# A change to a kernel

A Trainium2 kernel in Tile for eight cores. Each change is traced through the code before it is run; then its result is given, and at the end why.

## The inputs

From the reference program:

~~~python
kernel_name = 'mk_adj_preln_d2_adj_r2_1492f6'
_drawn_inputs = setup_float32
def setup_float32(seed: int=0):
    np.random.seed(seed)
    _w = jnp.asarray
    def _rec_inputs():
        import jax
        import jax.numpy as jnp
        _gk = jax.random.key(0)
        x = -0.0005207 + 1.001 * jax.random.normal(jax.random.fold_in(_gk, 1), (8192, 128), jnp.float32)
        _a = jax.random.bernoulli(jax.random.fold_in(_gk, 2), 0.000244141, (8192, 8192))
        _a = jnp.logical_or(_a, jnp.swapaxes(_a, -1, -2))
        _a = jnp.logical_or(_a, jnp.eye(8192, dtype=bool))
        _af = _a.astype(jnp.float32)
        adj = _af
        return (x, adj)
    x, adj = _rec_inputs()
    def _L0_gnn_setup():
        import jax, jax.numpy as jnp
        import numpy as np
        NEG_INF = -9000000000000000.0
        ALPHA = 0.2
        key = jax.random.key(0)
        ks = jax.random.split(key, 8)
        N, F = (4096, 128)
        h = jax.random.normal(ks[0], (N, F), dtype=jnp.float32)
        adj = jax.random.randint(ks[1], (N, N), 0, 2).astype(jnp.float32)
        W = jax.random.normal(ks[2], (F, F), dtype=jnp.float32) * 0.05
        a = jax.random.normal(ks[3], (2 * F, 1), dtype=jnp.float32) * 0.05
        w_ih = jax.random.normal(ks[4], (3 * F, F), dtype=jnp.float32) * 0.05
        w_hh = jax.random.normal(ks[5], (3 * F, F), dtype=jnp.float32) * 0.05
        b_ih = jax.random.normal(ks[6], (3 * F,), dtype=jnp.float32) * 0.05
        b_hh = jax.random.normal(ks[7], (3 * F,), dtype=jnp.float32) * 0.05
        return {'h': h, 'adj': adj, 'W': W, 'a': a, 'w_ih': w_ih, 'w_hh': w_hh, 'b_ih': b_ih, 'b_hh': b_hh}
    _L0_gnn_all = _L0_gnn_setup()
    _L0_gnn_in = {k: v for k, v in _L0_gnn_all.items() if k in ('W', 'a', 'w_ih', 'w_hh', 'b_ih', 'b_hh')}
    del _L0_gnn_all
    def _L1_gnn_setup():
        import jax, jax.numpy as jnp
        import numpy as np
        N_NODES = 8192
        D_FEAT = 128
        key = jax.random.key(0)
        k1, k2, k3 = jax.random.split(key, 3)
        x = jax.random.normal(k1, (N_NODES, D_FEAT), dtype=jnp.float32)
        adj_matrix = jax.random.uniform(k2, (N_NODES, N_NODES), dtype=jnp.float32) / N_NODES
        W = jax.random.normal(k3, (D_FEAT, D_FEAT), dtype=jnp.float32) / np.sqrt(D_FEAT)
        b = jnp.zeros((D_FEAT,), dtype=jnp.float32)
        return {'x': x, 'adj_matrix': adj_matrix, 'W': W, 'b': b}
    _L1_gnn_all = _L1_gnn_setup()
    _L1_gnn_in = {k: v for k, v in _L1_gnn_all.items() if k in ('W', 'b')}
    del _L1_gnn_all
    return {'x': x, 'adj': adj, 'L0_gnn_W': _L0_gnn_in['W'], 'L0_gnn_a': _L0_gnn_in['a'], 'L0_gnn_w_ih': _L0_gnn_in['w_ih'], 'L0_gnn_w_hh': _L0_gnn_in['w_hh'], 'L0_gnn_b_ih': _L0_gnn_in['b_ih'], 'L0_gnn_b_hh': _L0_gnn_in['b_hh'], 'L1_gnn_W': _L1_gnn_in['W'], 'L1_gnn_b': _L1_gnn_in['b']}
def setup_float32(seed=0):
    import zlib
    import numpy as np
    out = dict(_drawn_inputs(seed))
    spreads = {'L1_gnn_b': (0.0, 0.1)}
    factors = {'L0_gnn_a': 8.0, 'L0_gnn_b_hh': 4.693}
    for name, (base, spread) in spreads.items():
        noise = np.random.default_rng([zlib.crc32(name.encode()), seed]).standard_normal(out[name].shape)
        drawn = base * np.exp(spread * noise) if base else spread * noise
        out[name] = jnp.asarray(drawn.astype(out[name].dtype))
    for name, factor in factors.items():
        out[name] = (out[name] * factor).astype(out[name].dtype)
    return out
def setup_inputs():
    return {k: jnp.asarray(v).astype(jnp.bfloat16) for k, v in setup_float32(0).items()}
~~~

## The kernel

This version passes the check below.

~~~python
from concourse import mybir
import concourse.bass as bass
NC_ALL = ("core_a", "core_b", "hbm")
GROUPS = [list(range(8))]
A = mybir.AluOpType
F = mybir.ActivationFunctionType
BF = mybir.dt.bfloat16
F32 = mybir.dt.float32
I32 = mybir.dt.int32
ET = mybir.EngineType
AG = "R p f -> S p R f"
PW = 132
LIM = 36.0
LEAD = 8
def input_shard_spec():
    return {"x": (NC_ALL, None), "adj": (NC_ALL, None)}
def kernel(tc, ins, outs):
    with tc.manual_schedule(engines={ET.PE, ET.Activation, ET.DVE, ET.Pool, ET.SP}):
        body(tc, ins, outs)
def body(tc, ins, outs):
    nc = tc.nc
    out = outs[0]
    V, S, P, G = nc.vector, nc.scalar, nc.tensor, nc.gpsimd
    adj = ins["adj"].rearrange("(h p t) c -> h p t c", h=2, p=128, t=4)
    with tc.sbuf_pool(name="cst", bufs=1) as cst, \
            tc.sbuf_pool(name="stg", bufs=3) as stg, \
            tc.sbuf_pool(name="wrk", bufs=1) as wrk, \
            tc.sbuf_pool(name="xp", bufs=4) as xp, \
            tc.sbuf_pool(name="mp", bufs=2) as mp, \
            tc.sbuf_pool(name="tp", bufs=1) as tpool, \
            tc.psum_pool(name="pt", bufs=2) as ppt, \
            tc.psum_pool(name="pa", bufs=1) as ppa, \
            tc.psum_pool(name="pm", bufs=2) as ppm:
        def misc(name):
            return ppm.tile([128, 512], F32, name=name, tag="misc")
        order = [(hj, R) for hj in range(2) for R in range(8)]
        chs, pTs, Ts, Xs = {}, {}, {}, {}
        def load(n):
            if n >= 32:
                return
            h, (hj, R) = n // 16, order[n % 16]
            ch = stg.tile([128, 4, 512], BF, name="ch")
            chs[n] = ch
            c0 = R * 1024 + hj * 512
            nc.sync.dma_start(out=ch[:], in_=adj[h][:, :, c0:c0 + 512])
        def trans(n):
            pT = ppt.tile([128, 4, 512], BF, name="pT")
            pTs[n] = pT
            for tj in range(4):
                for t in range(4):
                    P.transpose(pT[:, tj, t * 128:(t + 1) * 128], chs[n][:, t, tj:tj + 509:4], ident[:])
        def evac(n, eng="act"):
            T = tpool.tile([128, 4, 512], BF, name=f"T{n}", tag=f"T{n}")
            Ts[n // 16, order[n % 16]] = T
            if eng == "act":
                S.activation(T[:], pTs[n][:], F.Copy)
            else:
                V.tensor_scalar(out=T[:].rearrange("p a b -> p (a b)").bitcast(I32), in0=pTs[n][:].rearrange("p a b -> p (a b)").bitcast(I32),
                                scalar1=0, scalar2=None, op0=A.bitwise_or)
        def front(n):
            if n < 32:
                trans(n)
                evac(n)
                load(n + 3)
        Ms = {}
        WHOLE = (15, 31)
        def mask(n):
            T = Ts[n // 16, order[n % 16]]
            M = tpool.tile([128, 4, 512], BF, name=f"M{n}", tag=f"T{24 + n}") if n < 6 else mp.tile([128, 4, 512], BF, name="M")
            V.tensor_scalar(out=M[:], in0=T[:], scalar1=0.0, scalar2=None, op0=A.is_gt)
            Ms[n] = M
        def weigh(n):
            h, (hj, R) = n // 16, order[n % 16]
            X = xp.tile([128, 4, 512], BF, name="X")
            Xs[n] = X
            if n not in Ms:
                mask(n)
            M = Ms[n]
            for tj in (2, 3, 0, 1):
                c = R * 4 + tj
                V.tensor_scalar(out=X[:, tj, :], in0=rho[:, h, :], scalar1=rall[:, hj, c:c + 1], scalar2=1.0, op0=A.mult, op1=A.max)
                if tj == 3 and n not in WHOLE:
                    G.tensor_tensor(out=X[:, 2:4, :], in0=X[:, 2:4, :], in1=M[:, 2:4, :], op=A.mult)
            w = 4 if n in WHOLE else 2
            V.tensor_tensor(out=X[:, 0:w, :], in0=X[:, 0:w, :], in1=M[:, 0:w, :], op=A.mult)
        accs = {}
        def mm(n, tjs):
            if not 0 <= n < 32:
                return
            h, (hj, R) = n // 16, order[n % 16]
            for tj in tjs:
                for t in range(4):
                    P.matmul(accs[h][:, t // 2, (t % 2) * PW:(t % 2) * PW + 129],
                             lhsT=Xs[n][:, tj, t * 128:(t + 1) * 128],
                             rhs=whv[:, hj, R, tj, 0:129],
                             start=(n % 16 == 0 and tj == 0 and t % 2 == 0), stop=(n % 16 == 15 and tj == 3),
                             skip_group_check=True)
        xt = cst.tile([128, 2, 4, 128], BF, name="xt")
        xv = ins["x"].rearrange("(h p t) d -> h p t d", h=2, p=128, t=4)
        nc.sync.dma_start(out=xt[:, 0], in_=xv[0])
        wnat0 = cst.tile([128, 128], BF, name="wnat0")
        wnat = tpool.tile([128, 8, 128], BF, name="wnat", tag="T30")
        nc.scalar.dma_start(out=wnat0[:], in_=ins["L0_gnn_W"][:, :])
        avec = cst.tile([128, 2], BF, name="avec")
        nc.scalar.dma_start(out=avec[:], in_=ins["L0_gnn_a"].rearrange("(k f) o -> f (k o)", k=2))
        nc.sync.dma_start(out=xt[:, 1], in_=xv[1])
        for n in range(3):
            load(n)
        idf = cst.tile([128, 128], F32, name="idf")
        V.memset(idf[:], 0.0)
        G.affine_select(out=idf[:], in_=idf[:], pattern=[[-1, 128]], compare_op=A.not_equal, fill=1.0, base=0, channel_multiplier=1)
        nhalf = cst.tile([128, 8], F32, name="nhalf")
        V.memset(nhalf[:], -0.5)
        ones2 = cst.tile([2, 128], BF, name="ones2")
        V.memset(ones2[:], 1.0)
        bias = cst.tile([2, 512], BF, name="bias")
        V.memset(bias[:], 0.0)
        pays = [cst.tile([128, 4, PW], BF, name=f"pay{hj}") for hj in range(2)]
        for p in pays:
            V.memset(p[:, :, 129], 0.0)
        ident = cst.tile([128, 128], BF, name="ident")
        V.tensor_copy(ident[:], idf[:])
        b1row = cst.tile([1, 128], BF, name="b1row")
        wh = cst.tile([128, 2, 8, 4 * PW], BF, name="wh")
        whv = wh[:].rearrange("p h r (k f) -> p h r k f", f=PW)
        def stats(src, ntile, pre):
            st = wrk.tile([128, ntile, 6], F32, name=pre + "st")
            for k in range(ntile):
                V.bn_stats(out=st[:, k, :], in_=src(k))
            return stats_b(st, ntile, pre)
        def stats_a(h):
            st = wrk.tile([128, 4, 6], F32, name=f"a{h}st")
            for k in range(4):
                V.bn_stats(out=st[:, k, :], in_=xt[:, h, k, :])
            return st, 4, f"a{h}"
        def stats_b(st, ntile, pre):
            mv = wrk.tile([128, ntile, 2], F32, name=pre + "mv")
            rs = wrk.tile([128, ntile], F32, name=pre + "rs")
            for k in range(ntile):
                V.bn_aggr(out=mv[:, k, :], in_=st[:, k, :])
            V.tensor_scalar(out=rs[:], in0=mv[:, :, 1], scalar1=1e-5, scalar2=None, op0=A.add)
            G.tensor_tensor(out=rs[:], in0=rs[:], in1=nhalf[:, 0:ntile], op=A.pow)
            return mv, rs
        xf = xt[:].rearrange("p h t d -> p (h t) d")
        hn = cst.tile([128, 8, 128], BF, name="hn")
        hT = cst.tile([128, 8, 128], BF, name="hT")
        wT = cst.tile([128, 8, 128], BF, name="wT")
        wmat = cst.tile([128, 130], BF, name="wmat")
        wsb = cst.tile([128, 128], BF, name="wsb")
        rho = cst.tile([128, 2, 512], BF, name="rho")
        rall = cst.tile([128, 2, 32], F32, name="rall")
        dl = cst.tile([128, 2, 4], F32, name="dl")
        def norm(h, mv, rs):
            for t in range(4):
                V.tensor_scalar(out=hn[:, 4 * h + t, :], in0=xf[:, 4 * h + t, :], scalar1=mv[:, t, 0:1], scalar2=rs[:, t:t + 1], op0=A.subtract, op1=A.mult)
        def flip(h):
            px = misc("px")
            pv = px[:, 0:256].bitcast(BF).rearrange("p (k i) -> p k i", k=4)
            for t in range(4):
                P.transpose(pv[:, t, :], hn[:, 4 * h + t, :], ident[:])
            V.tensor_scalar(out=hT[:, 4 * h:4 * h + 4, :], in0=pv, scalar1=0.0, scalar2=None, op0=A.max)
        def project(hj):
            pay = pays[hj]
            pwh = ppa.tile([128, 2, 512], F32, name="pwh", tag="acc")
            for t in range(4):
                P.matmul(pwh[:, t // 2, (t % 2) * 130:(t % 2) * 130 + 130], lhsT=hT[:, 4 * hj + t, :], rhs=wmat[:], start=t % 2 == 0, stop=True, skip_group_check=True)
            v = pwh[:, :, 0:260].rearrange("p b (k f) -> p b k f", f=130)
            pv = pay[:].rearrange("p (b k) f -> p b k f", b=2)
            dv = dl[:, hj, :].rearrange("p (b k) -> p b k", b=2)
            V.tensor_scalar(out=dv, in0=v[:, :, :, 129], scalar1=-LIM, scalar2=LIM, op0=A.max, op1=A.min)
            S.activation(dv, dv, F.Exp, scale=0.2)
            V.tensor_copy(pv[:, :, :, 130], v[:, :, :, 129])
            V.tensor_tensor(out=pv[:, :, :, 131], in0=v[:, :, :, 129], in1=pv[:, :, :, 130], op=A.subtract)
            V.tensor_copy(pay[:, :, 128], dl[:, hj, :])
            for b in range(2):
                V.tensor_tensor(out=pv[:, b, :, 0:128], in0=v[:, b, :, 0:128], in1=dv[:, b, :].unsqueeze(2).to_broadcast([128, 2, 128]), op=A.mult)
        def rows(h):
            pr = misc("pr")
            P.matmul(pr[:], lhsT=wsb[:], rhs=hT[:, 4 * h:4 * h + 4, :], start=True, stop=True)
            S.activation(rho[:, h, :], pr[:], F.Exp, scale=0.8)
            V.tensor_scalar(out=rho[:, h, :], in0=rho[:, h, :], scalar1=3.2e12, scalar2=None, op0=A.min)
        def cols(hj):
            whc = wh[:, hj].rearrange("p r (k f) -> p (r k) f", f=PW)
            V.tensor_tensor(out=rall[:, hj, :], in0=whc[:, :, 130], in1=whc[:, :, 131], op=A.add)
            V.tensor_scalar(out=rall[:, hj, :], in0=rall[:, hj, :], scalar1=-LIM, scalar2=LIM, op0=A.max, op1=A.min)
            S.activation(rall[:, hj, :], rall[:, hj, :], F.Exp, scale=0.8)
        pw = misc("pw")
        pwv = pw[:].bitcast(BF).rearrange("p (k i) -> p k i", k=8)
        P.transpose(pwv[:, 0, :], wnat0[:], ident[:])
        S.copy(wT[:, 0, :], pwv[:, 0, :])
        stt0 = stats_a(0)
        mv0, rs0 = stats_b(*stt0)
        V.tensor_copy(wmat[:, 0:128], wnat0[:])
        pwa = misc("pwa")
        P.matmul(pwa[:, 0:2], lhsT=wT[:, 0, :], rhs=avec[:], start=True, stop=True)
        S.copy(wmat[:, 128:130], pwa[:, 0:2])
        S.copy(wsb[:], pwa[:, 0:1].to_broadcast([128, 128]))
        stt1 = stats_a(1)
        norm(0, mv0, rs0)
        mv1, rs1 = stats_b(*stt1)
        flip(0)
        trans(0)
        evac(0)
        load(3)
        project(0)
        norm(1, mv1, rs1)
        flip(1)
        with tc.collective(replica_groups=GROUPS, shared_outs=[wh[:, 0], wh[:, 1]], sems=2) as cc:
            for hj in range(2):
                if hj == 1:
                    project(1)
                inc = cc.remote_dma_broadcast_einops(wh[:, hj], pays[hj][:].rearrange("p k f -> p (k f)"), remote_sem=cc.sems[hj], repeat=AG)
                cc.wait_inc(cc.sems[hj], inc, acquire=[wh[:, hj]])
        rows(0)
        for n in (1, 2):
            trans(n)
            evac(n)
            load(n + 3)
        mask(0)
        trans(3)
        evac(3, "dve")
        load(6)
        mask(1)
        V.tensor_scalar(out=hn[:], in0=hn[:], scalar1=0.0, scalar2=None, op0=A.max)
        trans(4)
        evac(4)
        load(7)
        mask(2)
        trans(5)
        evac(5, "dve")
        load(8)
        cols(0)
        rows(1)
        for n in (3, 5, 4):
            mask(n)
        front(6)
        front(7)
        b_ih = ins["L0_gnn_b_ih"].rearrange("(o n) -> o n", o=1)
        b_hh = ins["L0_gnn_b_hh"].rearrange("(o n) -> o n", o=1)
        w1T = wT[:, 1, :]
        wihT = wT[:, 2:5, :].rearrange("p g e -> p (g e)")
        whhT = wT[:, 5:8, :].rearrange("p g e -> p (g e)")
        b1b = cst.tile([128, 128], F32, name="b1b")
        def late_loads():
            nc.sync.dma_start(out=wnat[:, 1, :], in_=ins["L1_gnn_W"][:, :])
            nc.sync.dma_start(out=wnat[:, 2:5, :], in_=ins["L0_gnn_w_ih"].rearrange("(g e) f -> e g f", g=3))
            nc.sync.dma_start(out=wnat[:, 5:8, :], in_=ins["L0_gnn_w_hh"].rearrange("(g e) f -> e g f", g=3))
            nc.sync.dma_start(out=bias[0:1, 0:384], in_=b_ih)
            nc.sync.dma_start(out=bias[1:2, 0:256], in_=b_hh[:, 0:256])
            nc.sync.dma_start(out=bias[1:2, 384:512], in_=b_hh[:, 256:384])
            nc.sync.dma_start(out=b1row[:], in_=ins["L1_gnn_b"].rearrange("(o n) -> o n", o=1))
        def late_weights():
            pw = misc("pw2")
            pwv = pw[:].bitcast(BF).rearrange("p (k i) -> p k i", k=8)
            for k in range(1, 8):
                P.transpose(pwv[:, k, :], wnat[:, k, :], ident[:])
            S.copy(wT[:, 1:8, :], pwv[:, 1:8, :])
            pb1 = misc("pb1")
            P.matmul(pb1[:, 0:128], lhsT=ones2[0:1, :], rhs=b1row[:], start=True, stop=True)
            S.copy(b1b[:], pb1[:, 0:128])
        h2all = {}
        st8 = {}
        def t_norm(h):
            acc = accs[h]
            rden = wrk.tile([128, 2, 2], F32, name="rden")
            hp = wrk.tile([128, 4, 128], BF, name="hp")
            for b in range(2):
                av = acc[:, b, 0:2 * PW].rearrange("p (t f) -> p t f", f=PW)
                V.reciprocal(rden[:, b, :], av[:, :, 128])
                V.tensor_tensor(out=hp[:, 2 * b:2 * b + 2, :], in0=av[:, :, 0:128], in1=rden[:, b, :].unsqueeze(2).to_broadcast([128, 2, 128]), op=A.mult)
            st8["hp"] = hp
            st8["hpT"] = wrk.tile([128, 4, 128], BF, name="hpT")
            st8["gT"] = wrk.tile([128, 4, 128], BF, name="gT")
            for b in range(2):
                st8["rz", b] = wrk.tile([128, 2, 256], BF, name=f"rz{b}")
                st8["q", b] = wrk.tile([128, 2, 128], F32, name=f"q{b}")
                st8["n", b] = wrk.tile([128, 2, 128], BF, name=f"n{b}")
                st8["g", b] = wrk.tile([128, 2, 128], BF, name=f"g{b}")
                st8["h2", b] = wrk.tile([128, 2, 128], BF, name=f"h2_{b}")
        def t_hpT(h, b):
            if ("php", h) not in st8:
                php = misc("php")
                st8["php", h] = php[:, 0:256].bitcast(BF).rearrange("p (k i) -> p k i", k=4)
            phv = st8["php", h]
            for t in (2 * b, 2 * b + 1):
                P.transpose(phv[:, t, :], st8["hp"][:, t, :], ident[:])
            S.copy(st8["hpT"][:, 2 * b:2 * b + 2, :], phv[:, 2 * b:2 * b + 2, :])
        def t_gates_pre(h, o, k):
            P.matmul(o, lhsT=ones2[:], rhs=bias[:], start=True, stop=False, skip_group_check=True)
            P.matmul(o[:, 0:256], lhsT=hT[:, 4 * h + k, :], rhs=whhT[:, 0:256], start=False, stop=False, skip_group_check=True)
            P.matmul(o[:, 384:512], lhsT=hT[:, 4 * h + k, :], rhs=whhT[:, 256:384], start=False, stop=False, skip_group_check=True)
        def t_gates(o, k):
            P.matmul(o[:, 0:384], lhsT=st8["hpT"][:, k, :], rhs=wihT, start=False, stop=True, skip_group_check=True)
        def t_sig(pg, b, sl):
            S.activation(st8["rz", b][:, sl, :], pg[:, :, 0:256], F.Sigmoid)
        def t_q(pg, b, sl):
            q = st8["q", b]
            V.tensor_tensor(out=q[:, sl, :], in0=st8["rz", b][:, sl, 0:128], in1=pg[:, :, 384:512], op=A.mult)
            V.tensor_tensor(out=q[:, sl, :], in0=q[:, sl, :], in1=pg[:, :, 256:384], op=A.add)
        def t_tanh(b):
            S.activation(st8["n", b][:], st8["q", b][:], F.Tanh)
        def t_w(h, b):
            k0 = 4 * h + 2 * b
            e, xs = st8["g", b], xf[:, k0:k0 + 2, :]
            V.tensor_tensor(out=e[:], in0=st8["rz", b][:, :, 128:256], in1=hn[:, k0:k0 + 2, :], op=A.mult)
            V.tensor_tensor(out=xs, in0=xs, in1=e[:], op=A.add)
        def t_x1(h, b):
            k0 = 4 * h + 2 * b
            e, xs = st8["g", b], xf[:, k0:k0 + 2, :]
            V.scalar_tensor_tensor(out=e[:], in0=st8["rz", b][:, :, 128:256], scalar=1.0, in1=st8["n", b][:], op0=A.subtract, op1=A.mult)
            V.tensor_tensor(out=xs, in0=xs, in1=e[:], op=A.subtract)
            mv, st8["rs", b] = stats(lambda i: xs[:, i, :], 2, f"b{b}")
            for i in range(2):
                V.tensor_scalar(out=e[:, i, :], in0=xs[:, i, :], scalar1=mv[:, i, 0:1], scalar2=None, op0=A.subtract)
        def t_gT(h, b):
            if ("pgt", h) not in st8:
                pgt = misc("pgt")
                st8["pgt", h] = pgt[:, 0:256].bitcast(BF).rearrange("p (k i) -> p k i", k=4)
            pgv = st8["pgt", h]
            for i in range(2):
                P.transpose(pgv[:, 2 * b + i, :], st8["g", b][:, i, :], ident[:])
            S.activation(st8["gT"][:, 2 * b:2 * b + 2, :], pgv[:, 2 * b:2 * b + 2, :], F.Relu)
        def t_h2(h, b, cc):
            ph2 = misc("ph2")
            h2 = st8["h2", b]
            for i in range(2):
                P.matmul(ph2[:, i * 128:(i + 1) * 128], lhsT=st8["gT"][:, 2 * b + i, :], rhs=w1T, start=True, stop=True)
            for i in range(2):
                V.scalar_tensor_tensor(out=h2[:, i, :], in0=ph2[:, i * 128:(i + 1) * 128], scalar=st8["rs", b][:, i:i + 1], in1=b1b[:], op0=A.mult, op1=A.add)
            inc = cc.remote_dma_broadcast_einops(h2all[h, b][:], h2[:].rearrange("p t f -> p (t f)"), remote_sem=cc.sems[b], repeat=AG)
            cc.wait_inc(cc.sems[b], inc, acquire=[h2all[h, b][:]])
        def spread_tail():
            one = slice(0, 1), slice(1, 2)
            t_hpT(0, 0)
            t_hpT(0, 1)
            yield
            pg = {}
            for b in range(2):
                for i in range(2):
                    pg[i] = misc("pg")[:].rearrange("p (o f) -> p o f", o=1)
                    t_gates_pre(0, pg[i][:, 0, :], 2 * b + i)
                    t_gates(pg[i][:, 0, :], 2 * b + i)
                    t_sig(pg[i], b, one[i])
                if b == 1:
                    t_x1(0, 0)
                yield
                for i in range(2):
                    t_q(pg[i], b, one[i])
                t_tanh(b)
                t_w(0, b)
                yield
            t_gT(0, 0)
            t_x1(0, 1)
            yield
            for b in range(2):
                h2all[0, b] = stg.tile([128, 8, 256], BF, name=f"ha0{b}", tag="ch")
            with tc.collective(replica_groups=GROUPS, shared_outs=[h2all[0, 0][:], h2all[0, 1][:]], sems=2) as cc:
                t_h2(0, 0, cc)
                t_gT(0, 1)
                yield
                t_h2(0, 1, cc)
            yield
        def last_tail():
            both = slice(0, 2)
            pg = {0: ppt.tile([128, 2, 512], F32, name="pg0", tag="pT")}
            for i in range(2):
                t_gates_pre(1, pg[0][:, i, :], i)
            t_norm(1)
            pg[1] = ppa.tile([128, 2, 512], F32, name="pg1", tag="acc")
            some_l1(2)
            for b in range(2):
                t_hpT(1, b)
            some_l1(1)
            for i in range(2):
                t_gates(pg[0][:, i, :], i)
            t_sig(pg[0], 0, both)
            for i in range(2):
                t_gates_pre(1, pg[1][:, i, :], 2 + i)
                t_gates(pg[1][:, i, :], 2 + i)
            t_sig(pg[1], 1, both)
            some_l1(8)
            for b in range(2):
                t_q(pg[b], b, both)
                t_tanh(b)
                t_w(1, b)
            t_x1(1, 0)
            t_gT(1, 0)
            with tc.collective(replica_groups=GROUPS, shared_outs=[h2all[1, 0][:], h2all[1, 1][:]], sems=2) as cc:
                some_l1(2)
                t_h2(1, 0, cc)
                t_x1(1, 1)
                some_l1(1)
                t_gT(1, 1)
                some_l1(1)
                t_h2(1, 1, cc)
        L1 = {}
        def l1(p, ih, R, ts=(0, 1, 2, 3)):
            hj, b = p
            for i in range(2):
                for t in ts:
                    P.matmul(L1["acc"][:, ih, t * 128:(t + 1) * 128],
                             lhsT=Ts[ih, (hj, R)][:, 2 * b + i, t * 128:(t + 1) * 128],
                             rhs=h2all[hj, b][:, R, i * 128:(i + 1) * 128],
                             start=(p == (0, 0) and R == 0 and i == 0 and t == 0),
                             stop=(p == (1, 1) and R == 7 and i == 1),
                             skip_group_check=True)
        early = [((0, b), ih, R) for b in range(2) for R in range(8) for ih in range(2)]
        def some_l1(k):
            for _ in range(k):
                if early:
                    l1(*early.pop(0))
        tail0 = None
        for n in range(32):
            if n == 0:
                accs[0] = ppa.tile([128, 2, 512], F32, name="acc0", tag="acc")
            if n == 2:
                cols(1)
                late_loads()
            if n == 10:
                late_weights()
            if tail0 is not None:
                next(tail0, None)
            front(n + LEAD)
            if n < 32:
                weigh(n)
            if n == 16:
                mm(14, (2, 3))
                mm(15, (0, 1, 2, 3))
                t_norm(0)
                tail0 = spread_tail()
                accs[1] = ppa.tile([128, 2, 512], F32, name="acc1", tag="acc")
            elif n == 17:
                mm(16, (0, 1))
            else:
                mm(n - 2, (2, 3))
                mm(n - 1, (0, 1))
            if n == 24:
                L1["acc"] = ppt.tile([128, 2, 512], F32, name="l1acc", tag="pT")
            if n >= 27:
                some_l1(2)
        mm(30, (2, 3))
        mm(31, (0, 1, 2, 3))
        for b in range(2):
            h2all[1, b] = xp.tile([128, 8, 256], BF, name=f"ha1{b}", tag="X")
        last_tail()
        some_l1(99)
        every = cst.tile([128, 4, 8, 256], BF, name="every", tag="wh")
        ov = out.rearrange("(r h p u t) f -> h u p r (t f)", r=8, h=2, p=128, u=2, t=2)
        obs = [cst.tile([128, 512], BF, name=f"ob{ih}", tag=f"pay{ih}") for ih in range(2)]
        for R in range(8):
            for ih in range(2):
                l1((1, 0), ih, R)
        with tc.collective(replica_groups=GROUPS, shared_outs=[every[:, k] for k in range(4)], sems=4) as cc:
            for ih in range(2):
                for u in range(2):
                    k = 2 * ih + u
                    for R in range(8):
                        l1((1, 1), ih, R, (2 * u, 2 * u + 1))
                    ob = obs[ih][:, 256 * u:256 * u + 256]
                    k0 = 4 * ih + 2 * u
                    V.tensor_tensor(out=ob, in0=L1["acc"][:, ih, 256 * u:256 * u + 256], in1=xf[:, k0:k0 + 2, :].rearrange("p k f -> p (k f)"), op=A.add)
                    inc = cc.remote_dma_broadcast_einops(every[:, k], ob, remote_sem=cc.sems[k], repeat=AG)
                    cc.wait_inc(cc.sems[k], inc, acquire=[every[:, k]])
        for k in range(4):
            nc.sync.dma_start(out=ov[k // 2, k % 2], in_=every[:, k])
~~~

## The check

Each version is built for the chip and then run in the instruction-level simulator with its race detector on. The run must end, and the outputs must be finite and agree with the reference within bounds. A version can fail by a data race, a semaphore race, a deadlock, NaN or inf, wrong values, a read of memory that it has not written, or a refusal by the build. The simulator fills memory that was never written with NaN and refuses most reads of bytes that still belong to an earlier tile. Tile gives a tile its slot at its first write; tiles of one tag take their slots in the order in which the code first writes them, while other ready work may be reordered; a deadlock over slots is found when the kernel is built.

## Change 1, to the kernel above

~~~diff
--- before.py
+++ after.py
@@ -11,7 +11,7 @@
 AG = "R p f -> S p R f"
 PW = 132
 LIM = 36.0
-LEAD = 8
+LEAD = 4
 def input_shard_spec():
     return {"x": (NC_ALL, None), "adj": (NC_ALL, None)}
 def kernel(tc, ins, outs):
@@ -43,10 +43,11 @@
             chs[n] = ch
             c0 = R * 1024 + hj * 512
             nc.sync.dma_start(out=ch[:], in_=adj[h][:, :, c0:c0 + 512])
-        def trans(n):
-            pT = ppt.tile([128, 4, 512], BF, name="pT")
-            pTs[n] = pT
-            for tj in range(4):
+        def trans(n, tjs=(0, 1, 2, 3)):
+            if n not in pTs:
+                pTs[n] = ppt.tile([128, 4, 512], BF, name="pT")
+            pT = pTs[n]
+            for tj in tjs:
                 for t in range(4):
                     P.transpose(pT[:, tj, t * 128:(t + 1) * 128], chs[n][:, t, tj:tj + 509:4], ident[:])
         def evac(n, eng="act"):
@@ -81,6 +82,8 @@
                 V.tensor_scalar(out=X[:, tj, :], in0=rho[:, h, :], scalar1=rall[:, hj, c:c + 1], scalar2=1.0, op0=A.mult, op1=A.max)
                 if tj == 3 and n not in WHOLE:
                     G.tensor_tensor(out=X[:, 2:4, :], in0=X[:, 2:4, :], in1=M[:, 2:4, :], op=A.mult)
+            if n + 1 < 32 and n + 1 not in Ms:
+                mask(n + 1)
             w = 4 if n in WHOLE else 2
             V.tensor_tensor(out=X[:, 0:w, :], in0=X[:, 0:w, :], in1=M[:, 0:w, :], op=A.mult)
         accs = {}
@@ -150,20 +153,27 @@
         rho = cst.tile([128, 2, 512], BF, name="rho")
         rall = cst.tile([128, 2, 32], F32, name="rall")
         dl = cst.tile([128, 2, 4], F32, name="dl")
-        def norm(h, mv, rs):
-            for t in range(4):
+        def norm(h, mv, rs, ts=(0, 1, 2, 3)):
+            for t in ts:
                 V.tensor_scalar(out=hn[:, 4 * h + t, :], in0=xf[:, 4 * h + t, :], scalar1=mv[:, t, 0:1], scalar2=rs[:, t:t + 1], op0=A.subtract, op1=A.mult)
         def flip(h):
+            flip_pe(h)
+            flip_dve(h)
+        pxs = {}
+        def flip_dve(h):
+            V.tensor_scalar(out=hT[:, 4 * h:4 * h + 4, :], in0=pxs[h], scalar1=0.0, scalar2=None, op0=A.max)
+        def flip_pe(h):
             px = misc("px")
             pv = px[:, 0:256].bitcast(BF).rearrange("p (k i) -> p k i", k=4)
             for t in range(4):
                 P.transpose(pv[:, t, :], hn[:, 4 * h + t, :], ident[:])
-            V.tensor_scalar(out=hT[:, 4 * h:4 * h + 4, :], in0=pv, scalar1=0.0, scalar2=None, op0=A.max)
-        def project(hj):
+            pxs[h] = pv
+        def project(hj, mid=lambda: None):
             pay = pays[hj]
             pwh = ppa.tile([128, 2, 512], F32, name="pwh", tag="acc")
             for t in range(4):
                 P.matmul(pwh[:, t // 2, (t % 2) * 130:(t % 2) * 130 + 130], lhsT=hT[:, 4 * hj + t, :], rhs=wmat[:], start=t % 2 == 0, stop=True, skip_group_check=True)
+            mid()
             v = pwh[:, :, 0:260].rearrange("p b (k f) -> p b k f", f=130)
             pv = pay[:].rearrange("p (b k) f -> p b k f", b=2)
             dv = dl[:, hj, :].rearrange("p (b k) -> p b k", b=2)
@@ -197,14 +207,17 @@
         S.copy(wsb[:], pwa[:, 0:1].to_broadcast([128, 128]))
         stt1 = stats_a(1)
         norm(0, mv0, rs0)
+        flip_pe(0)
+        trans(0, (0, 1))
         mv1, rs1 = stats_b(*stt1)
-        flip(0)
-        trans(0)
+        flip_dve(0)
+        project(0, lambda: norm(1, mv1, rs1, (0, 1)))
+        trans(0, (2, 3))
+        norm(1, mv1, rs1, (2, 3))
         evac(0)
         load(3)
-        project(0)
-        norm(1, mv1, rs1)
         flip(1)
+        trans(1, (0, 1))
         with tc.collective(replica_groups=GROUPS, shared_outs=[wh[:, 0], wh[:, 1]], sems=2) as cc:
             for hj in range(2):
                 if hj == 1:
@@ -212,29 +225,17 @@
                 inc = cc.remote_dma_broadcast_einops(wh[:, hj], pays[hj][:].rearrange("p k f -> p (k f)"), remote_sem=cc.sems[hj], repeat=AG)
                 cc.wait_inc(cc.sems[hj], inc, acquire=[wh[:, hj]])
         rows(0)
-        for n in (1, 2):
-            trans(n)
-            evac(n)
-            load(n + 3)
         mask(0)
-        trans(3)
-        evac(3, "dve")
-        load(6)
+        trans(1, (2, 3))
+        evac(1)
+        load(4)
+        trans(2)
+        evac(2, "dve")
+        load(5)
         mask(1)
+        cols(0)
         V.tensor_scalar(out=hn[:], in0=hn[:], scalar1=0.0, scalar2=None, op0=A.max)
-        trans(4)
-        evac(4)
-        load(7)
-        mask(2)
-        trans(5)
-        evac(5, "dve")
-        load(8)
-        cols(0)
-        rows(1)
-        for n in (3, 5, 4):
-            mask(n)
-        front(6)
-        front(7)
+        front(3)
         b_ih = ins["L0_gnn_b_ih"].rearrange("(o n) -> o n", o=1)
         b_hh = ins["L0_gnn_b_hh"].rearrange("(o n) -> o n", o=1)
         w1T = wT[:, 1, :]
@@ -320,8 +321,9 @@
             for i in range(2):
                 P.transpose(pgv[:, 2 * b + i, :], st8["g", b][:, i, :], ident[:])
             S.activation(st8["gT"][:, 2 * b:2 * b + 2, :], pgv[:, 2 * b:2 * b + 2, :], F.Relu)
-        def t_h2(h, b, cc):
-            ph2 = misc("ph2")
+        def t_h2(h, b, cc, ph2=None):
+            if ph2 is None:
+                ph2 = misc("ph2")
             h2 = st8["h2", b]
             for i in range(2):
                 P.matmul(ph2[:, i * 128:(i + 1) * 128], lhsT=st8["gT"][:, 2 * b + i, :], rhs=w1T, start=True, stop=True)
@@ -360,39 +362,46 @@
                 yield
                 t_h2(0, 1, cc)
             yield
-        def last_tail():
-            both = slice(0, 2)
-            pg = {0: ppt.tile([128, 2, 512], F32, name="pg0", tag="pT")}
+        def last_pre(pg):
+            pg[0] = ppt.tile([128, 2, 512], F32, name="pg0", tag="pT")
+            pg[1] = [misc("pg1") for _ in range(2)]
             for i in range(2):
                 t_gates_pre(1, pg[0][:, i, :], i)
+            for i in range(2):
+                t_gates_pre(1, pg[1][i][:], 2 + i)
+        def last_tail(pg):
             t_norm(1)
-            pg[1] = ppa.tile([128, 2, 512], F32, name="pg1", tag="acc")
-            some_l1(2)
-            for b in range(2):
-                t_hpT(1, b)
+            scr = ppa.tile([128, 2, 512], F32, name="scr", tag="acc")
+            st8["php", 1] = scr[:, 0, 0:256].bitcast(BF).rearrange("p (k i) -> p k i", k=4)
+            st8["pgt", 1] = scr[:, 0, 256:512].bitcast(BF).rearrange("p (k i) -> p k i", k=4)
             some_l1(1)
+            t_hpT(1, 0)
+            t_hpT(1, 1)
+            some_l1(1)
             for i in range(2):
                 t_gates(pg[0][:, i, :], i)
-            t_sig(pg[0], 0, both)
-            for i in range(2):
-                t_gates_pre(1, pg[1][:, i, :], 2 + i)
-                t_gates(pg[1][:, i, :], 2 + i)
-            t_sig(pg[1], 1, both)
-            some_l1(8)
-            for b in range(2):
-                t_q(pg[b], b, both)
-                t_tanh(b)
-                t_w(1, b)
+            t_sig(pg[0], 0, slice(0, 2))
+            for i in range(2):
+                t_gates(pg[1][i][:], 2 + i)
+                t_sig(pg[1][i][:].rearrange("p (o f) -> p o f", o=1), 1, slice(i, i + 1))
+            some_l1(6)
+            t_q(pg[0], 0, slice(0, 2))
+            t_tanh(0)
+            for i in range(2):
+                t_q(pg[1][i][:].rearrange("p (o f) -> p o f", o=1), 1, slice(i, i + 1))
+            t_tanh(1)
+            t_w(1, 0)
             t_x1(1, 0)
             t_gT(1, 0)
+            t_w(1, 1)
+            t_x1(1, 1)
             with tc.collective(replica_groups=GROUPS, shared_outs=[h2all[1, 0][:], h2all[1, 1][:]], sems=2) as cc:
-                some_l1(2)
-                t_h2(1, 0, cc)
-                t_x1(1, 1)
+                some_l1(1)
+                t_h2(1, 0, cc, scr[:, 1, 0:256])
                 some_l1(1)
                 t_gT(1, 1)
                 some_l1(1)
-                t_h2(1, 1, cc)
+                t_h2(1, 1, cc, scr[:, 1, 256:512])
         L1 = {}
         def l1(p, ih, R, ts=(0, 1, 2, 3)):
             hj, b = p
@@ -416,6 +425,8 @@
             if n == 2:
                 cols(1)
                 late_loads()
+            if n == 5:
+                rows(1)
             if n == 10:
                 late_weights()
             if tail0 is not None:
@@ -434,15 +445,17 @@
             else:
                 mm(n - 2, (2, 3))
                 mm(n - 1, (0, 1))
-            if n == 24:
+            if n == 28:
                 L1["acc"] = ppt.tile([128, 2, 512], F32, name="l1acc", tag="pT")
-            if n >= 27:
+            if n >= 28:
                 some_l1(2)
         mm(30, (2, 3))
+        pg = {}
+        last_pre(pg)
         mm(31, (0, 1, 2, 3))
         for b in range(2):
             h2all[1, b] = xp.tile([128, 8, 256], BF, name=f"ha1{b}", tag="X")
-        last_tail()
+        last_tail(pg)
         some_l1(99)
         every = cst.tile([128, 4, 8, 256], BF, name="every", tag="wh")
         ov = out.rearrange("(r h p u t) f -> h u p r (t f)", r=8, h=2, p=128, u=2, t=2)
~~~

### Trace

1. The diff, in order.
- `LEAD` goes from 8 to 4. `front(n + LEAD)` therefore issues its transposes, `evac` and `load` later relative to the tail generator (tags `pT`, `T*`, `ch`).
- `trans` takes `tjs` and creates `pTs[n]` once.
- `weigh` calls `mask(n + 1)` before its last multiply (tags `T24`..`T29`, then pool `mp`).
- `norm` takes `ts`, `flip` splits into `flip_pe` and `flip_dve` (tag `misc`), and `project` takes `mid`.
- The prologue is reordered. Only transposes 0 to 3 and masks 0 and 1 are done before the loop.
- `t_h2` takes `ph2`. The new `last_pre` fills `pg0` (tag `pT`) and two `pg1` tiles (`misc`). `last_tail` uses `scr` (tag `acc`).
- `rows(1)` moves to n == 5, and `L1["acc"]` is created at n == 28.

2. Prologue transposes. `trans(0, (0, 1))` creates pT0 and `trans(0, (2, 3))` finds it in `pTs`, so `evac(0)` reads four written slabs. `trans(1, (0, 1))` takes the second slot; the remaining half comes before `evac(1)`. `trans(2)` needs pT0 released, and `evac(0)` precedes it. Loads 0, 1, 2 come first, then `load(3)`, `load(4)`, `load(5)` and, through `front(3)`, `load(6)`, each after the last transpose of the tile it replaces. The loop starts at `front(4)` and reaches 31 at n = 27, so no index is skipped.

3. Is normalization or projection reading something early? `mv1, rs1` are bound before the lambda runs. `mid()` writes hn slabs 4 and 5, and `norm(1, mv1, rs1, (2, 3))` writes 6 and 7, all before `flip(1)`. `flip_dve(0)` writes hT 0..3 before the matmuls of `project(0)`. The in-place clamp of `hn` still follows both flips. `pwh` for `project(1)` reuses the single `acc` slot after the DVE reads of the first. Each reader has its writer ahead of it.

4. Masks. `mask(2)` is first called in `weigh(1)`; T2 was evacuated before the loop. In general `weigh(n)` needs T(n+1), and `front(n+4)` is already issued. M2..M5 take T26..T29; `evac(24)` to `evac(29)` run at n = 20 to 25, long after those masks' readers. From M6 on, `mp` has two slots: at n = 7, M8 needs M6 free, whose readers are the Pool and DVE multiplies of `weigh(6)`. A middle trip at n = 15 has M15 and M16 live. Two slots suffice, because M(n-1)'s readers are issued one trip earlier.

5. rho and rall. `rows(1)` at n = 5 fills `rho[:, 1]`, first read at n = 16. `cols(0)` precedes the loop; `cols(1)` at n = 2 precedes n = 8. The `misc` tile `pr` has a free slot at n = 5.

6. Question: do the `ha0*` tiles, which share tag `ch` (three slots), deadlock now? The tail starts stepping at n = 17, so its collective opens at n = 23, before `front(27)`. At that point ch27, ch28 and ch29 are loaded and untransposed, whereas with LEAD 8 only ch31 was pending. So ha00 must wait for `trans(27)`, later in the code. PE reaches `trans(27)` after `t_h2(0,0)` and `t_gT(0,1)`, whose inputs are DVE and ACT work. Nothing on PE reads `ha0*` until `some_l1` at n = 28. The pT slot needs `evac(25)`, issued at n = 21. The wait ends.

7. The rest of that tag, by hand. If slots go in broadcast order: ch27 to ha00, ch28 to ch30 (after `trans(28)`, n = 24), ch29 to ha01 (after `trans(29)`, n = 25), then ch31 after `trans(30)` at n = 26. If both receive buffers are claimed at the collective's entry: ch27 to ha00, ch28 to ha01, ch29 to ch30, and again ch31 after `trans(30)`. In either order `trans(31)` at n = 27 has its load. A freed slot is taken from a free pool, so ch31 need not wait for ha00.

8. Could the issuing queue, held on this slot, hold PE in turn? Pool held at the broadcast delays `G.tensor_tensor` of `weigh(23)`. PE before `trans(29)` needs only `mm(22, (2, 3))`, whose Pool product was issued at n = 22, and `mm(23, (0, 1))`, whose product is DVE's. DVE reaches `t_h2(0,1)` after `mask(24)`, which waits on Pool's `weigh(22)`, also earlier. SP held there has loads 28 and 29 already issued. No cycle forms for these queues. The engine that issues the broadcast and the collective's ready rule are not printed; an ACT issue that waits on both buffers would be the one dangerous case, since `t_gT(0,1)` needs ACT before PE reaches `trans(28)`.

9. PSUM space. `pT` is 4096 B times two, four banks; `acc` two; `misc` two: eight in all, unchanged. L1acc is first written at n = 28 and takes pT30's slot. `pg0` takes pT31's, evacuated at n = 27. The two `pg1` tiles take both `misc` slots, and the remaining users of `misc` are gone, because `php`, `pgt` and `ph2` now lie in `scr`. Had any of them stayed in `misc`, it would have waited on `t_q`; none does.

10. Accumulation in the last tail. Each `pg` block owns a bank: the bias matmul has `start=True`, then the hidden and input parts add. No other group starts in those banks between `last_pre` and `t_gates`. `mm(31)` is in the acc banks. The PSUM page of the Trainium skill says a starting matmul clears bits for its whole bank, not data; in `scr` bank 1 the four ph2 blocks are single start-and-stop matmuls, so clearing is harmless. Bank 0 holds only transposes.

11. Collisions in `scr`: `t_hpT(1,1)` writes bank 0 while ACT copies the first half, and `t_h2(1,1)` writes bank 1 after DVE reads of the first half. These are one tile's bank, so Tile orders the pairs. `scr` itself follows `t_norm(1)`'s DVE reads of acc1. `st8["php", 1]` and `st8["pgt", 1]` match the keys tested by the helpers, and `bitcast` of 256 fp32 gives 512 bf16, viewed as 4 by 128.

12. Shapes and L1. `pg[1][i][:]` is [128, 512], viewed as [128, 1, 512] for `t_sig` and `t_q`, with slice `i:i+1`. `t_x1(1,1)` moves earlier but follows `t_w(1,1)` and `t_tanh(1)`. L1 pops 8 in the loop, 11 in the tail and the rest at `some_l1(99)`; the first entry of each `ih` carries the start flag. SBUF does not grow.

13. Forecast: a pass. The riskiest new access is the ha00 write into ch27's slot; it is closed by PE reaching `trans(27)` with no dependence on that buffer. What doubt remains is a slot deadlock there through unprinted collective behaviour.

Verdict before the run: it passes the check (chance of passing: 79 in 100).

### Result

The version passed the check.

## Why change 1 passed

A near version read memory that it had not written, or went out of bounds:

~~~text
concourse.bass_interp.WorkerFailure: Worker process crashed during simulation: 1 (exit code 1), 2 (exit code 1), 3 (exit code 1), 4 (exit code 1), 5 (exit code 1), 6 (exit code 1), 7 (exit code 1), 8 (exit code 1)
Worker 1 raised RuntimeError: Attempt to read data for sbuf tensor rho_161 (id: 27) accessed memory that's uninitialized
(The other workers' errors are in this exception's `raised`, and on stderr.)
~~~

From that version to this one:

~~~diff
--- before.py
+++ after.py
@@ -426,4 +426,6 @@
                 cols(1)
                 late_loads()
+            if n == 5:
+                rows(1)
             if n == 10:
                 late_weights()
~~~

`rows` is the only code that writes `rho`, half `h` per call, through the `Exp` activation and then the clamp to 3.2e12. Change 1 removes `rows(1)` from the prologue, so only `rows(0)` remains there, and half 1 depends on the added `if n == 5:` / `rows(1)`. In `weigh`, `h = n // 16`, so trips 0 to 15 read `rho[:, 0, :]` and the first read of `rho[:, 1, :]` is at n = 16, eleven trips after the write. The operands of `rows(1)` exist by then: `flip(1)` wrote `hT` slabs 4 to 7 in the prologue, and `wsb` was copied earlier.

The near version differs only by lacking those two lines. Its message says a read of `rho_161` met memory that is uninitialized. It names the tensor but not the reading instruction; likely it is the `V.tensor_scalar` of `weigh(16)`, the first to read half 1. The deciding rule is the check's own, repeated by the message: a read such as this one, of bytes never written, is refused.

The slot reuse under `LEAD = 4` also passed: the run ended, so the `ha0*` tiles sharing tag `ch` made no deadlock in this build.

On a chip. No chip run of this version is shown, and a pass in the simulator leaves that open.

The trace in hindsight. The forecast was right. Step 5 decided it: "`rows(1)` at n = 5 fills `rho[:, 1]`, first read at n = 16", which recounts correctly. Recounted: four, two and two PSUM banks; 8 L1 entries in the loop, 11 in the tail, 13 left of 32; ch27 to ch29 untransposed at n = 23. Step 8 rested on lines not printed, the collective's issuing engine and ready rule; the pass settles that no deadlock arises there for the checker. Step 13 ranked that slot wait as riskiest, while the near run broke at the moved `rows(1)`.

To carry over. When a change moves the only call that fills one half of a buffer from a prologue into a loop, find the first trip whose index selects that half and check that the call is still there and comes earlier.
